# A change to a kernel

A Trainium2 kernel in raw Bass. Each change is traced through the code before it is run; then its result is given, and at the end why.

## The inputs

From the reference program:

~~~python
kernel_name = 'mk_macaron_d1_jaxref_r8_874bb7'
~~~

The reference program's inputs, by name, type and shape:

~~~text
L0_attn_x: float32 [4, 512, 128]
L0_attn_attn_W: float32 [128, 256]
L0_attn_attn_b: float32 [256]
L0_attn_freq_W: float32 [256, 64]
L0_attn_freq_b: float32 [64]
L0_attn_out_W: float32 [128, 128]
L0_attn_out_b: float32 [128]
L0_attn_proj_W: float32 [128, 128]
L0_attn_proj_b: float32 [128]
L0_attn_identity: float32 [128]
L0_ffn_norm_weight: float32 [128]
L0_ffn_router_w: float32 [8, 128]
L0_ffn_router_b: float32 [8]
L0_ffn_fc1_w: float32 [8, 512, 128]
L0_ffn_fc1_b: float32 [8, 512]
L0_ffn_fc2_w: float32 [8, 128, 512]
L0_ffn_fc2_b: float32 [8, 128]
~~~

## The kernel

This version passes the check below. Parts that the changes do not touch are left out, as marked.

~~~python
from contextlib import ExitStack
import numpy as np
import concourse.bass as bass
from concourse import mybir
BATCHES, SEQ, C = 4, 512, 128
P = 128
TOKENS = BATCHES * SEQ
TILES = TOKENS // P
TPB = SEQ // P
EXPERTS, FF = 8, 512
CAP = TOKENS // EXPERTS
FT = FF // P
CT = CAP // P
NF = 64
STEPS = (SEQ - 1).bit_length()
PAD = SEQ // 2
ROW = C + EXPERTS
BLOB = FF + FT * C + FT
LN_EPS, RMS_EPS, MM_EPS, GATE_EPS = 1e-5, 1e-5, 1e-6, 1e-9
PER_TURN = float(1.0 / (2.0 * np.pi))
ROUND = 1.5 * 2.0**23
TWO_PI = 6.283185
DIGITS = 8
SHIFTS = [26, 22, 18, 14, 10, 6, 2, 0]
SEGS = P // EXPERTS
ALU = mybir.AluOpType
ACT = mybir.ActivationFunctionType
F32 = mybir.dt.float32
BF16 = mybir.dt.bfloat16
I32 = mybir.dt.int32
U32 = mybir.dt.uint32
X = mybir.AxisListType.X
CF = {}
for _name, _width in (("ident", P), ("below", P), ("same", P), ("tile_of", TILES), ("slot", CAP), ("part", CT),
                      ("half", CT), ("parity", 2), ("third", 3), ("quarter", P), ("base", 2)):
    CF[_name] = (sum(w for _, w in CF.values()), _width)
CF_WIDTH = sum(w for _, w in CF.values())
def constant_tables():
    f = np.zeros((P, CF_WIDTH), np.float32)
    at = {k: slice(o, o + w) for k, (o, w) in CF.items()}
    p = np.arange(P)
    e, g = p // SEGS, p % SEGS
    f[:, at["ident"]] = np.eye(P)
    f[:, at["below"]] = (e[:, None] == e[None]) & (g[:, None] < g[None])
    f[:, at["same"]] = e[:, None] == e[None]
    f[:, at["tile_of"]] = g[:, None] == np.arange(TILES)[None]
    f[:, at["slot"]] = np.arange(CAP)[None]
    f[:, at["part"]] = p[:, None] + P * np.arange(CT)[None]
    f[:, at["half"]] = f[:, at["part"]] + 0.5
    f[:, at["parity"]] = (e % 2)[:, None] == np.arange(2)[None]
    f[:, at["third"]] = p[:, None] == np.arange(3)[None]
    f[:, at["quarter"]] = (np.arange(P) >= NF)[None] * 0.25
    f[:, at["base"]] = (g * P)[:, None] * f[:, at["parity"]]
    i = np.zeros((P, 2 * DIGITS), np.int32)
    for d, s in enumerate(SHIFTS):
        i[:, d] = g << s
        i[:, DIGITS + d] = s
    i[:, DIGITS - 1] = np.where(g < 4, g, 0x40000000)
    return f, i
class Chain:
    def __init__(self, eng, sem):
        self.eng, self.sem, self.n, self.base = eng, sem, 0, 0
    def mark(self, ins):
        ins.then_inc(self.sem, 1)
        self.n += 1
    def wait(self):
        self.eng.wait_ge(self.sem, self.base + self.n)
    def link(self, ins):
        self.mark(ins)
        self.wait()
def build(nc, x, attn_w, attn_b, freq_w, freq_b, out_w, out_b, proj_w, proj_b, identity,
          norm_w, router_wt, router_b, blob, fc2_b, const_f, const_i, out):
    ctx = ExitStack()
    with ctx:
        def sb(name, shape, dt=F32):
            return ctx.enter_context(nc.sbuf_tensor(name, shape, dt))
        def sem(name):
            return ctx.enter_context(nc.semaphore(name))
        rows_dram = [nc.dram_tensor(f"rows{k}", [TOKENS, ROW], F32, kind="Internal").ap() for k in range(2)]
        acc_dram = [nc.dram_tensor(f"acc{k}", [TOKENS, C], F32, kind="Internal").ap() for k in range(2)]
        cf = sb("cf", [P, CF_WIDTH])
        ci = sb("ci", [P, 2 * DIGITS], I32)
        def at_const(name):
            return CF[name][0], CF[name][0] + CF[name][1]
        def const(name):
            return cf[:, slice(*at_const(name))]
        ident = const("ident")
        xres = sb("xres", [P, TILES, C])
        normed = sb("normed", [P, TILES, ROW])
        stats = sb("stats", [P, TILES, 6])
        mv = sb("mv", [P, TILES, 2])
        newton = sb("newton", [P, 3, TILES])
        newton_b = sb("newton_b", [P, TILES])
        shift_by = sb("shift_by", [P, TILES])
        norm_col = sb("norm_col", [P, 1])
        router_sb = sb("router_sb", [P, EXPERTS])
        router_bias = sb("router_bias", [P, EXPERTS])
        normed_t = sb("normed_t", [P, 2, SEQ])
        logits = sb("logits", [P, TILES, EXPERTS])
        expd = sb("expd", [P, TILES, EXPERTS])
        tok_max = sb("tok_max", [P, TILES])
        tok_sum = sb("tok_sum", [P, TILES])
        tok_rec = sb("tok_rec", [P, TILES])
        prob_et = sb("prob_et", [P, EXPERTS, TILES])
        prob_wide = sb("prob_wide", [P, TILES, EXPERTS, SEGS])
        prefix = sb("prefix", [P, 1], I32)
        cand = sb("cand", [P, 1], I32)
        digit = sb("digit", [P, 1], I32)
        passing = sb("passing", [P, 1])
        enough = sb("enough", [P, 1], BF16)
        compared = sb("compared", [P, TOKENS], BF16)
        prob_t = sb("prob_t", [P, P])
        above = sb("above", [P, P])
        equal = sb("equal", [P, P])
        equal_rank = sb("equal_rank", [P, P])
        picked_eq = sb("picked_eq", [P, P])
        picked = sb("picked", [P, P])
        rank = sb("rank", [P, P])
        ranks_bf = sb("ranks_bf", [P, 2, P], BF16)
        tile_cnt = sb("tile_cnt", [P, 3])
        allowed = sb("allowed", [P, 1])
        picked_end = sb("picked_end", [P, 1])
        own = sb("own", [P, CAP])
        owner = sb("owner", [P, CAP], BF16)
        gates_t = sb("gates_t", [P, P])
        same_bf = sb("same_bf", [P, P], BF16)
        before = sb("before", [P, EXPERTS * CT, P], BF16)
# ... lines 128 to 141 left out
        zeros = sb("zeros", [P, TPB * C])
# ... lines 143 to 164 left out
        quad = ctx.enter_context(nc.psum_tensor("quad", [P, 4, SEQ], F32))
        bank = [ctx.enter_context(nc.psum_tensor(f"bank{i}", [P, SEQ], F32)) for i in range(4)]
        s_const = sem("s_const")
        s_x = [sem(f"s_x{b}") for b in range(BATCHES)]
        s_wts = sem("s_wts")
        s_zeros = sem("s_zeros")
        s_fc2_bias = sem("s_fc2_bias")
        s_expert = [sem(f"s_expert{e}") for e in range(EXPERTS)]
        s_pool = sem("s_pool")
        s_setup = sem("s_setup")
        s_attn_setup = sem("s_attn_setup")
        s_out = sem("s_out")
        s_dve = sem("s_dve")
        ffn = []
        for k in range(2):
            f = {}
            for n in ("normed", "normed_act", "shift", "norm_ps", "norm_t", "logit", "centred", "exp", "prob",
                      "prob_et", "prob_ps", "prob_t", "wide", "cand_ps", "enough", "digit_ps", "cnt", "cnt_ps",
                      "pcnt", "pcnt_ps", "owner", "rank_ps", "token_act", "token", "gates", "gsum_ps", "rows",
                      "take_ps", "take_t", "hid_ps", "hid", "y_ps", "y", "acc", "res",
                      *(f"taken{e}" for e in range(EXPERTS)),
                      *(f"back{b}" for b in range(BATCHES))):
                f[n] = sem(f"s{k}_{n}")
            ffn.append(f)
        a_shift = sem("a_shift")
        a_normed = sem("a_normed")
        a_normed_act = sem("a_normed_act")
        a_norm_ps = sem("a_norm_ps")
        a_norm_t = sem("a_norm_t")
        a_qv_ps = sem("a_qv_ps")
        a_qv = sem("a_qv")
        a_f = sem("a_f")
        a_turns = sem("a_turns")
        a_frac = sem("a_frac")
        a_waves = sem("a_waves")
        a_z = sem("a_z")
        a_qtok = sem("a_qtok")
        a_qt = sem("a_qt")
        a_q = sem("a_q")
        a_gated = sem("a_gated")
        a_proj = sem("a_proj")
        a_res = sem("a_res")
        block = ctx.enter_context(nc.Block())
        x_tiles = x.rearrange("b (t p) c -> p (b t) c", p=P)
        out_tiles = out.rearrange("b (t p) c -> p (b t) c", p=P)
        blob_e = blob.rearrange("(e p) n -> e p n", p=P)
        @block.sync
        def _(sp):
            for b in range(BATCHES):
                tiles = slice(b * TPB, (b + 1) * TPB)
                sp.dma_start(xres[:, tiles, :], x_tiles[:, tiles, :]).then_inc(s_x[b], 16)
            sp.dma_start(cf[:, :], const_f).then_inc(s_const, 16)
            sp.dma_start(ci[:, :], const_i).then_inc(s_const, 16)
            sp.dma_start(norm_col[:, :], norm_w.rearrange("(p a) -> p a", a=1)).then_inc(s_const, 16)
            sp.dma_start(router_sb[:, :], router_wt).then_inc(s_const, 16)
            sp.dma_start(router_bias[:, :], router_b.rearrange("(a e) -> a e", a=1).to_broadcast([P, EXPERTS]))\
              .then_inc(s_const, 16)
            sp.dma_start(attn_w_sb[:, :], attn_w).then_inc(s_wts, 16)
            sp.dma_start(attn_b_sb[:, :], attn_b).then_inc(s_wts, 16)
            sp.dma_start(freq_in[:, :, :], freq_w.rearrange("(h p) n -> p h n", p=P)).then_inc(s_wts, 16)
            sp.dma_start(out_w_sb[:, :], out_w).then_inc(s_wts, 16)
            sp.dma_start(proj_w_sb[:, :], proj_w).then_inc(s_wts, 16)
            sp.dma_start(ident_col[:, :], identity.rearrange("(p a) -> p a", a=1)).then_inc(s_wts, 16)
            for half in range(2):
                sp.dma_start(rows3[:, 0, half * NF:(half + 1) * NF],
                             freq_b.rearrange("(a n) -> a n", a=1).to_broadcast([3, NF])).then_inc(s_wts, 16)
            for n, b in enumerate((out_b, proj_b)):
                sp.dma_start(rows3[:, 1 + n, :], b.rearrange("(a n) -> a n", a=1).to_broadcast([3, C]))\
                  .then_inc(s_wts, 16)
            for k in range(2):
                f = ffn[k]
                sp.wait_ge(f["prob"], 1)
                sp.dma_start(rows_dram[k].rearrange("(t p) n -> p t n", p=P), normed[:, :, :]).then_inc(f["rows"], 16)
                if k == 0:
                    sp.dma_start(fc2_bias[:, :, :].rearrange("p e c -> p (e c)"),
                                 fc2_b.rearrange("(a e) c -> a (e c)", a=1).to_broadcast([P, EXPERTS * C]))\
                      .then_inc(s_fc2_bias, 16)
                    for e in range(EXPERTS):
                        sp.dma_start(weights[:, e, :], blob_e[e, :, :]).then_inc(s_expert[e], 16)
                sp.wait_ge(f["acc"], 16 * BATCHES + 32 * EXPERTS)
                for b in range(BATCHES):
                    tiles = slice(b * TPB, (b + 1) * TPB)
                    sp.dma_start(acc_sb[:, tiles, :], acc_dram[k].rearrange("(t p) c -> p t c", p=P)[:, tiles, :])\
                      .then_inc(f[f"back{b}"], 16)
            for b in range(BATCHES):
                tiles = slice(b * TPB, (b + 1) * TPB)
                sp.wait_ge(ffn[1]["res"], b + 1)
                sp.dma_start(out_tiles[:, tiles, :], xres[:, tiles, :]).then_inc(s_out, 16)
            sp.wait_ge(s_out, 16 * BATCHES)
        def attention_setup(chain):
            g = nc.gpsimd
            chain.eng.wait_ge(s_const, 16 * 5)
            chain.eng.wait_ge(s_wts, 16 * 10)
            g.tensor_copy(q[:, :, 0:PAD], ident_col[:, :].rearrange("p (a b) -> p a b", a=1)
                          .to_broadcast([P, BATCHES, PAD])).then_inc(s_attn_setup, 1)
            for d in range(2):
                g.tensor_scalar(freq_sb[:, :, d, :], freq_in[:, :, :], PER_TURN, None, ALU.mult)\
# ... lines 262 to 277 left out
        def _(pool):
            chain = Chain(pool, s_pool)
            nc.gpsimd.memset(zeros[:, :], 0.0).then_inc(s_zeros, 1)
            nc.gpsimd.memset(ones3[:, :], 1.0).then_inc(s_setup, 1)
            pool.wait_ge(s_zeros, 1)
            for k in range(2):
                for b in range(BATCHES):
                    pool.dma_start(acc_dram[k].rearrange("(p t) c -> p (t c)", p=P)[:, b * TPB * C:(b + 1) * TPB * C],
                                   zeros[:, :]).then_inc(ffn[k]["acc"], 16)
            attention_setup(chain)
            def gather(f, k, e):
                pool.wait_ge(f["token"], e // 2 + 1)
                for c in range(CT):
                    n = e * CT + c
                    nc.gpsimd.indirect_dma_start(
                        out=taken[:, e, c, :], out_offset=None, in_=rows_dram[k],
                        in_offset=bass.IndirectOffsetOnAxis(ap=token_i[:, n:n + 1], axis=0))\
                      .then_inc(f[f"taken{e}"], 16)
            def scatter(f, k, e):
                pool.wait_ge(f["acc"], 16 * BATCHES + 32 * e)
                pool.wait_ge(f["y"], e + 1)
                for c in range(CT):
                    n = e * CT + c
                    nc.gpsimd.indirect_dma_start(
                        out=acc_dram[k], out_offset=bass.IndirectOffsetOnAxis(ap=token_i[:, n:n + 1], axis=0),
                        in_=y_gated[:, e % 4, c, :], in_offset=None, compute_op=ALU.add).then_inc(f["acc"], 16)
            for k in range(2):
                f = ffn[k]
                pool.wait_ge(f["rows"], 16)
                ahead = EXPERTS
                for e in range(ahead):
                    gather(f, k, e)
                for e in range(EXPERTS):
                    scatter(f, k, e)
                    if e + ahead < EXPERTS:
                        gather(f, k, e + ahead)
        @block.scalar
        def _(act):
            def normalise_odd(b, ready):
                for g in range(b * TPB + 1, (b + 1) * TPB, 2):
                    ins = nc.scalar.activation(normed[:, g, 0:C], xres[:, g, :], ACT.Identity,
                                               bias=shift_by[:, g:g + 1], scale=newton[:, 1, g:g + 1])
                ins.then_inc(ready, 1)
            def ffn_act(k):
                f = ffn[k]
                nc.scalar.preload_act_table(ACT.Exp)
                act.wait_ge(f["shift"], 1)
                normalise_odd(0, f["normed_act"])
                normalise_odd(1, f["normed_act"])
                if k == 0:
                    act.wait_ge(s_const, 16 * 5)
                for b in range(BATCHES):
                    act.wait_ge(f["norm_ps"], b + 1)
                    if b >= 2:
                        act.wait_ge(f["logit"], b - 1)
                    nc.scalar.activation(normed_t[:, b % 2, :], bank[b % 2][:, :], ACT.Copy, scale=norm_col[:, 0:1])\
                      .then_inc(f["norm_t"], 1)
                    if b < 2:
                        normalise_odd(b + 2, f["normed_act"])
                act.wait_ge(f["centred"], 1)
                nc.scalar.activation(expd[:, :, :], logits[:, :, :], ACT.Exp).then_inc(f["exp"], 1)
                act.wait_ge(f["prob"], 1)
                for b in range(BATCHES):
                    tiles = slice(b * TPB, (b + 1) * TPB)
                    nc.scalar.activation(
                        prob_wide[:, tiles, :, :],
                        normed[:, tiles, C:ROW].rearrange("p t (e a) -> p t e a", a=1)
                        .to_broadcast([P, TPB, EXPERTS, SEGS]), ACT.Copy).then_inc(f["wide"], 1)
                act.wait_ge(f["prob_ps"], 1)
                nc.scalar.activation(prob_t[:, :], bank[0][:, 0:P], ACT.Copy).then_inc(f["prob_t"], 1)
                act.wait_ge(f["rank_ps"], 4)
                for m in range(2 * CT):
                    n = TILES - 2 * CT + m
                    nc.scalar.activation(before[:, n, 0:P - 1], quad[:, 3, m * P:(m + 1) * P - 1], ACT.Sign,
                                         bias=const("half")[:, m % CT:m % CT + 1], scale=-1.0,
                                         accum_out=token_in[:, n:n + 1])
                nc.scalar.activation(token_f[:, TILES - 2 * CT:TILES],
                                     quad[:, 3, :].rearrange("p (m t) -> p m t", t=P)[:, :, P - 1], ACT.Copy)\
                    .then_inc(f["token_act"], 1)
                for e in range(EXPERTS):
                    for half in range(2):
                        act.wait_ge(f["hid_ps"], 2 * e + half + 1)
                        for t in range(2):
                            ft = 2 * half + t
# ... lines 362 to 366 left out
            nc.scalar.preload_act_table(ACT.Sin)
            act.wait_ge(a_shift, 1)
            normalise_odd(0, a_normed_act)
            normalise_odd(1, a_normed_act)
            for b in range(BATCHES):
                act.wait_ge(a_norm_ps, b + 1)
                if b >= 2:
                    act.wait_ge(a_qv_ps, b - 1)
                nc.scalar.activation(normed_t[:, b % 2, :], bank[b % 2][:, :], ACT.Copy).then_inc(a_norm_t, 1)
                if b < 2:
                    normalise_odd(b + 2, a_normed_act)
                act.wait_ge(a_qv_ps, b + 1)
                nc.scalar.activation(q[:, b, PAD:PAD + SEQ], bank[2][:, :], ACT.Identity,
                                     bias=attn_b_sb[:, 0:1])
                nc.scalar.activation(v[:, b, :], bank[3][:, :], ACT.Identity,
                                     bias=attn_b_sb[:, 1:2]).then_inc(a_qv, 1)
            def copy_q(b, u):
                act.wait_ge(a_qt, u + 1)
                nc.scalar.activation(q[:, b, PAD:PAD + SEQ], bank[b % 2][:, :], ACT.Copy).then_inc(a_q, 1)
            def sines(b, u):
                act.wait_ge(a_frac, u + 1)
                nc.scalar.activation(waves[:, b % 2, :], frac[:, b % 2, :], ACT.Sin, scale=-TWO_PI)\
                  .then_inc(a_waves, 1)
            def whole_turns(b, u):
                act.wait_ge(a_f, u + 1)
                nc.scalar.activation(turns[:, b % 2, :], quad[:, b % 2, :], ACT.Copy, bias=ROUND).then_inc(a_turns, 1)
            for u in range(BATCHES):
                if u >= 3:
# ... lines 395 to 411 left out
        def _(dve):
            chain = Chain(dve, s_dve)
            link = chain.link
            def token_stats(b):
                for g in range(b * TPB, (b + 1) * TPB):
                    chain.mark(nc.vector.bn_stats(stats[:, g, :], xres[:, g, :]))
                chain.wait()
                for g in range(b * TPB, (b + 1) * TPB):
                    chain.mark(nc.vector.bn_aggr(mv[:, g, :], stats[:, g, :]))
            def inverse_root(mul, add, ready):
                val, y, y2 = newton[:, 0, :], newton[:, 1, :], newton[:, 2, :]
                link(nc.vector.tensor_scalar(val, mv[:, :, 1], mul, add, ALU.mult, ALU.add))
                link(nc.vector.tensor_scalar(y.bitcast(I32), val.bitcast(I32), -0.5, 1597463007.0,
                                             ALU.mult, ALU.add))
                for _ in range(3):
                    link(nc.vector.tensor_tensor(y2, y, y, ALU.mult))
                    link(nc.vector.scalar_tensor_tensor(newton_b[:, :], y2, -0.5, val, ALU.mult, ALU.mult))
                    link(nc.vector.scalar_tensor_tensor(y, newton_b[:, :], 1.5, y, ALU.add, ALU.mult))
                nc.vector.scalar_tensor_tensor(shift_by[:, :], mv[:, :, 0], -1.0, y, ALU.mult, ALU.mult)\
                    .then_inc(ready, 1)
            def normalise_even(ready):
                for b in range(BATCHES):
                    for g in range(b * TPB, (b + 1) * TPB, 2):
                        ins = nc.vector.tensor_scalar(normed[:, g, 0:C], xres[:, g, :], mv[:, g, 0:1],
                                                      newton[:, 1, g:g + 1], ALU.subtract, ALU.mult)
                    ins.then_inc(ready, 1)
            def over_tiles(a):
                return a.rearrange("p (t a) -> p t a", a=1).to_broadcast([P, TILES, EXPERTS])
            def ffn_dve(k):
                f = ffn[k]
                chain.wait()
                inverse_root(1.0 + RMS_EPS, LN_EPS * RMS_EPS, f["shift"])
                normalise_even(f["normed"])
                dve.wait_ge(f["logit"], BATCHES)
                link(nc.vector.tensor_tensor(
                    logits[:, :, :], bank[2][:, 0:P].rearrange("p (t e) -> p t e", e=EXPERTS),
                    router_bias[:, :].rearrange("p (a e) -> p a e", a=1).to_broadcast([P, TILES, EXPERTS]), ALU.add))
                link(nc.vector.tensor_reduce(tok_max[:, :], logits[:, :, :], X, ALU.max))
                nc.vector.tensor_tensor(logits[:, :, :], logits[:, :, :], over_tiles(tok_max[:, :]),
                                        ALU.subtract).then_inc(f["centred"], 1)
                dve.wait_ge(f["exp"], 1)
                link(nc.vector.tensor_reduce(tok_sum[:, :], expd[:, :, :], X, ALU.add))
                link(nc.vector.reciprocal(tok_rec[:, :], tok_sum[:, :]))
                nc.vector.tensor_tensor(normed[:, :, C:ROW], expd[:, :, :], over_tiles(tok_rec[:, :]),
                                        ALU.mult).then_inc(f["prob"], 1)
                nc.vector.tensor_tensor(
                    prob_et[:, :, :], expd[:, :, :].rearrange("p t e -> p e t"),
                    tok_rec[:, :].rearrange("p (a t) -> p a t", a=1).to_broadcast([P, EXPERTS, TILES]),
                    ALU.mult).then_inc(f["prob_et"], 1)
                link(nc.vector.memset(prefix[:, :], 0))
                dve.wait_ge(f["cand_ps"], 1)
                link(nc.vector.tensor_tensor(cand[:, :], prefix[:, :], ci[:, 0:1], ALU.bitwise_or))
                for d in range(DIGITS):
                    link(nc.vector.tensor_scalar(compared[:, :], quad[:, :, :].rearrange("p a b -> p (a b)"),
                                                 cand[:, :].bitcast(F32), None, ALU.is_ge, ALU.add,
                                                 accum_out=passing[:, :]))
                    nc.vector.tensor_scalar(enough[:, :], passing[:, :], float(CAP), None, ALU.is_ge)\
                        .then_inc(f["enough"], 1)
                    last = d == DIGITS - 1
                    if not last:
                        link(nc.vector.tensor_tensor(cand[:, :], prefix[:, :], ci[:, d + 1:d + 2], ALU.bitwise_or))
                    dve.wait_ge(f["digit_ps"], d + 1)
                    link(nc.vector.tensor_scalar(digit[:, :], bank[1][:, 0:1], -1.0, None, ALU.add))
                    shift = ci[:, DIGITS + d:DIGITS + d + 1]
                    if not last:
                        chain.mark(nc.vector.scalar_tensor_tensor(cand[:, :], digit[:, :], shift, cand[:, :],
                                                                  ALU.logical_shift_left, ALU.bitwise_or))
                    link(nc.vector.scalar_tensor_tensor(prefix[:, :], digit[:, :], shift, prefix[:, :],
                                                        ALU.logical_shift_left, ALU.bitwise_or))
                thr = prefix[:, :].bitcast(F32)
                dve.wait_ge(f["prob_t"], 1)
                chain.mark(nc.vector.tensor_scalar(above[:, :], prob_t[:, :], thr, None, ALU.is_gt, ALU.add,
                                                   accum_out=tile_cnt[:, 0:1]))
                nc.vector.tensor_scalar(equal[:, :], prob_t[:, :], thr, None, ALU.is_equal, ALU.add,
                                        accum_out=tile_cnt[:, 1:2]).then_inc(f["cnt"], 1)
                dve.wait_ge(f["cnt"], 1)
                link(nc.vector.tensor_tensor_scan(equal_rank[:, :], equal[:, :], equal[:, :], 0.0,
                                                  ALU.add, ALU.bypass))
                dve.wait_ge(f["cnt_ps"], 1)
                link(nc.vector.tensor_scalar(allowed[:, :], bank[1][:, 8:9], -1.0, float(CAP), ALU.mult, ALU.add))
                link(nc.vector.tensor_tensor(allowed[:, :], allowed[:, :], bank[1][:, 9:10], ALU.subtract))
                link(nc.vector.scalar_tensor_tensor(picked_eq[:, :], equal_rank[:, :], allowed[:, :], equal[:, :],
                                                    ALU.is_le, ALU.mult))
                nc.vector.scalar_tensor_tensor(picked[:, :], picked_eq[:, :], 1.0, above[:, :], ALU.mult, ALU.add,
                                               accum_out=tile_cnt[:, 2:3]).then_inc(f["pcnt"], 1)
                dve.wait_ge(f["pcnt"], 1)
                nc.vector.tensor_tensor(gates_t[:, :], prob_t[:, :], picked[:, :], ALU.mult).then_inc(f["gates"], 1)
                link(nc.vector.tensor_tensor_scan(rank[:, :], picked[:, :], picked[:, :], 0.0, ALU.add, ALU.bypass))
                dve.wait_ge(f["pcnt_ps"], 1)
                first_slot = bank[1][:, 16:17]
                for par in range(2):
# ... lines 503 to 506 left out
                nc.vector.scalar_tensor_tensor(owner[:, :], const("slot"), first_slot, own[:, :],
                                               ALU.is_ge, ALU.mult).then_inc(f["owner"], 1)
                for n in range(4):
                    cols = slice(4 * n, 4 * n + 4)
                    if n < 3:
                        dve.wait_ge(f["rank_ps"], n + 1)
                        ranks = quad[:, n, :].rearrange("p (m t) -> p m t", t=P)
                        chain.mark(nc.vector.tensor_copy(token_f[:, cols], ranks[:, :, P - 1]))
                        for m in range(2 * CT):
                            chain.mark(nc.vector.tensor_scalar(
                                before[:, 4 * n + m, 0:P - 1], ranks[:, m, 0:P - 1],
                                const("part")[:, m % CT:m % CT + 1], None,
                                ALU.is_le, ALU.add, accum_out=token_in[:, 4 * n + m:4 * n + m + 1]))
                        chain.wait()
                    else:
                        dve.wait_ge(f["token_act"], 1)
                        link(nc.vector.tensor_scalar(token_in[:, cols], token_in[:, cols], 0.5, (P - 1) / 2,
                                                     ALU.mult, ALU.add))
                    nc.vector.tensor_tensor(token_i[:, cols], token_f[:, cols], token_in[:, cols],
                                            ALU.add).then_inc(f["token"], 1)
                dve.wait_ge(f["gsum_ps"], 1)
                link(nc.vector.tensor_scalar(gate_cap[:, :], bank[3][:, 0:TILES], GATE_EPS, None, ALU.max))
                link(nc.vector.reciprocal(gate_rec[:, :], gate_cap[:, :]))
                link(nc.vector.tensor_scalar(gate_sum[:, :], gate_rec[:, :], 0.5, None, ALU.mult))
                def evacuate(e):
                    dve.wait_ge(f["take_ps"], e + 1)
                    nc.vector.tensor_scalar(taken_t[:, e % 2, :], bank[e % 2][:, 0:CAP], norm_col[:, 0:1], None,
                                            ALU.mult).then_inc(f["take_t"], 1)
                def output(e):
                    dve.wait_ge(f["y_ps"], e + 1)
                    if e >= 4:
                        dve.wait_ge(f["acc"], 16 * BATCHES + 32 * (e - 3))
                    link(nc.vector.tensor_tensor(
                        y_sum[:, e % 2, :, :], bank[2 + e % 2][:, 0:CAP].rearrange("p (a c) -> p a c", a=CT),
                        fc2_bias[:, e, :].rearrange("p (a c) -> p a c", a=1).to_broadcast([P, CT, C]), ALU.add))
                    for c in range(CT):
                        ins = nc.vector.tensor_scalar(y_gated[:, e % 4, c, :], y_sum[:, e % 2, c, :],
                                                      taken[:, e, c, C + e:C + e + 1], None, ALU.mult)
                    ins.then_inc(f["y"], 1)
                if k == 0:
                    dve.wait_ge(s_fc2_bias, 16)
                evacuate(0)
                for e in range(1, EXPERTS):
# ... lines 550 to 554 left out
            def residual(k, b):
                f = ffn[k]
                dve.wait_ge(f[f"back{b}"], 16)
                for g in range(b * TPB, (b + 1) * TPB):
                    ins = nc.vector.scalar_tensor_tensor(xres[:, g, :], acc_sb[:, g, :], gate_sum[:, g:g + 1],
                                                         xres[:, g, :], ALU.mult, ALU.add)
                    if g < (b + 1) * TPB - 1:
                        chain.mark(ins)
                ins.then_inc(f["res"], 1)
                dve.wait_ge(f["res"], b + 1)
            for b in range(BATCHES):
                dve.wait_ge(s_x[b], 16)
                token_stats(b)
            dve.wait_ge(s_const, 16 * 5)
            nc.vector.tensor_copy(ranks_bf[:, :, P - 1], const("base"))
            nc.vector.tensor_copy(same_bf[:, :], const("same")).then_inc(s_setup, 1)
            ffn_dve(0)
            for b in range(BATCHES):
                residual(0, b)
                token_stats(b)
            chain.wait()
            inverse_root(1.0, LN_EPS, a_shift)
            normalise_even(a_normed)
            def fractions(b, u, first=False):
                dve.wait_ge(a_turns, u + 1)
                if not first:
                    dve.wait_ge(a_waves, u - 1)
                nc.vector.scalar_tensor_tensor(frac[:, b % 2, :], turns[:, b % 2, :], -ROUND, quad[:, b % 2, :],
                                               ALU.add, ALU.subtract).then_inc(a_frac, 1)
            def unit_norm(b, u, first=False):
                z = quad[:, 2 + b % 2, :].rearrange("p (t c) -> p t c", c=C)
                dve.wait_ge(a_z, u + 1)
                link(nc.vector.tensor_reduce(z_max[:, b % 2, :], z, X, ALU.max, apply_absolute_value=True))
                link(nc.vector.tensor_scalar(z_max[:, b % 2, :], z_max[:, b % 2, :], MM_EPS, None, ALU.add))
                link(nc.vector.reciprocal(z_rec[:, b % 2, :], z_max[:, b % 2, :]))
                if not first:
                    dve.wait_ge(a_qt, u - 1)
                nc.vector.tensor_tensor(
                    q_tok[:, b % 2, :, :], z,
                    z_rec[:, b % 2, :].rearrange("p (t a) -> p t a", a=1).to_broadcast([P, TPB, C]),
                    ALU.mult).then_inc(a_qtok, 1)
            for u in range(BATCHES):
                fractions(u, u, first=u < 2)
# ... lines 598 to 610 left out
            def add_projected(b):
                dve.wait_ge(a_proj, b + 1)
                link(nc.vector.tensor_tensor(
                    xres[:, b * TPB:(b + 1) * TPB, :], bank[2 + b % 2][:, :].rearrange("p (t c) -> p t c", c=C),
                    xres[:, b * TPB:(b + 1) * TPB, :], ALU.add))
                token_stats(b)
            for b in range(BATCHES):
                dve.wait_ge(a_q, units - BATCHES + b + 1)
                if b >= 2:
                    dve.wait_ge(a_proj, b - 1)
                nc.vector.tensor_tensor(gated[:, b % 2, :], q[:, b, PAD:PAD + SEQ], v[:, b, :],
                                        ALU.mult).then_inc(a_gated, 1)
                if b >= 1:
                    add_projected(b - 1)
# ... lines 625 to 629 left out
        def _(pe):
            def transposes(b, ready, ps_free=None):
                for t in range(TPB):
                    ins = nc.tensor.transpose(bank[b % 2][:, t * P:(t + 1) * P], normed[:, b * TPB + t, 0:C], ident)
                ins.then_inc(ready, 1)
            def ffn_pe(k):
                f = ffn[k]
                def logit_tiles(b):
                    pe.wait_ge(f["norm_t"], b + 1)
                    for t in range(TPB):
                        g = b * TPB + t
                        ins = nc.tensor.matmul(bank[2][:, g * EXPERTS:(g + 1) * EXPERTS],
                                               normed_t[:, b % 2, t * P:(t + 1) * P], router_sb[:, :],
                                               start=True, stop=True)
                    ins.then_inc(f["logit"], 1)
                for b in range(BATCHES):
                    pe.wait_ge(f["normed"], b + 1)
                    pe.wait_ge(f["normed_act"], b + 1)
                    transposes(b, f["norm_ps"])
                    if b >= 1:
                        logit_tiles(b - 1)
                logit_tiles(BATCHES - 1)
                pe.wait_ge(f["prob_et"], 1)
                nc.tensor.transpose(bank[0][:, 0:P], prob_et[:, :, :].rearrange("p e t -> p (e t)"), ident)\
                    .then_inc(f["prob_ps"], 1)
                for b in range(BATCHES):
                    pe.wait_ge(f["wide"], b + 1)
                    for t in range(TPB):
                        ins = nc.tensor.transpose(quad[:, b, t * P:(t + 1) * P],
                                                  prob_wide[:, b * TPB + t, :, :].rearrange("p e j -> p (e j)"), ident)
                ins.then_inc(f["cand_ps"], 1)
                for d in range(DIGITS):
                    pe.wait_ge(f["enough"], d + 1)
                    nc.tensor.matmul(bank[1][:, 0:1], same_bf[:, :], enough[:, :], start=True, stop=True)\
                        .then_inc(f["digit_ps"], 1)
                pe.wait_ge(f["cnt"], 1)
                nc.tensor.matmul(bank[1][:, 8:9], const("same"), tile_cnt[:, 0:1], start=True, stop=True)
                nc.tensor.matmul(bank[1][:, 9:10], const("below"), tile_cnt[:, 1:2], start=True, stop=True)\
                    .then_inc(f["cnt_ps"], 1)
                pe.wait_ge(f["pcnt"], 1)
                nc.tensor.matmul(bank[1][:, 16:17], const("below"), tile_cnt[:, 2:3], start=True, stop=True)\
                    .then_inc(f["pcnt_ps"], 1)
                pe.wait_ge(f["gates"], 1)
                nc.tensor.matmul(bank[3][:, 0:TILES], gates_t[:, :], const("tile_of"), start=True, stop=True)\
                    .then_inc(f["gsum_ps"], 1)
                pe.wait_ge(f["owner"], 1)
                for e in range(EXPERTS):
                    quarter = slice(32 * (e // 2), 32 * (e // 2) + 32)
# ... lines 678 to 684 left out
                def take(e):
                    pe.wait_ge(f[f"taken{e}"], 32)
                    for c in range(CT):
                        ins = nc.tensor.transpose(bank[e % 2][:, c * P:(c + 1) * P], taken[:, e, c, 0:C], ident)
                    ins.then_inc(f["take_ps"], 1)
                def fc1(e):
                    pe.wait_ge(f["take_t"], e + 1)
                    if k == 0:
                        pe.wait_ge(s_expert[e], 16)
                    for ft in range(FT):
                        ins = nc.tensor.matmul(quad[:, 2 * (e % 2) + ft // 2, (ft % 2) * CAP:(ft % 2 + 1) * CAP],
                                               weights[:, e, ft * P:(ft + 1) * P], taken_t[:, e % 2, :],
                                               start=True, stop=True)
                        if ft % 2:
                            ins.then_inc(f["hid_ps"], 1)
                def fc2(e):
                    if e >= 2:
                        pe.wait_ge(f["y"], e - 1)
                    for c in range(CT):
                        for ft in range(FT):
                            if c == 0 and ft % 2 == 0:
                                pe.wait_ge(f["hid"], 2 * e + ft // 2 + 1)
                            ins = nc.tensor.matmul(bank[2 + e % 2][:, c * P:(c + 1) * P],
                                                   hidden[:, e % 2, ft, c * P:(c + 1) * P],
                                                   weights[:, e, FF + ft * C:FF + (ft + 1) * C],
                                                   start=ft == 0, stop=ft == FT - 1)
                    ins.then_inc(f["y_ps"], 1)
# ... lines 712 to 734 left out
            def phases(b, u, shift, first=False):
# ... lines 736 to 745 left out
                nc.tensor.matmul(f_ps, freq_sb[:, 0, :, :].rearrange("p d n -> p (d n)"),
                                 q[:, b, bass.ds(PAD - shift, SEQ)], start=False, stop=False)
                nc.tensor.matmul(f_ps, bias3[:, 0, :], ones3[:, :], start=False, stop=True).then_inc(a_f, 1)
            def row_bias(dst, which):
                nc.tensor.matmul(dst, ones3[:, 0:P], bias3[:, which:which + 1, :].to_broadcast([3, TPB, C]),
                                 start=True, stop=False)
            def scanned(b, u, first=False):
                pe.wait_ge(a_waves, u + 1)
                if not first:
                    pe.wait_ge(a_qtok, u - 1)
                z_ps = quad[:, 2 + b % 2, :]
                for t in range(TPB):
                    nc.tensor.matmul(z_ps[:, t * P:(t + 1) * P], waves[:, b % 2, t * P:(t + 1) * P], out_w_sb[:, :],
                                     start=t == 0, stop=False, skip_group_check=True)
                nc.tensor.matmul(z_ps, ones3[:, 0:P], bias3[:, 1:2, :].to_broadcast([3, TPB, C]),
                                 start=False, stop=True, skip_group_check=True).then_inc(a_z, 1)
            def back(b, u, first=False):
                pe.wait_ge(a_qtok, u + 1)
                if not first:
                    pe.wait_ge(a_q, u - 1)
                for t in range(TPB):
                    ins = nc.tensor.transpose(bank[b % 2][:, t * P:(t + 1) * P], q_tok[:, b % 2, t, :], ident)
                ins.then_inc(a_qt, 1)
# ... lines 769 to 786 left out
            for b in range(BATCHES):
# ... lines 788 to 792 left out
                nc.tensor.matmul(p_ps, ones3[:, 0:P], bias3[:, 2:3, :].to_broadcast([3, TPB, C]),
                                 start=False, stop=True, skip_group_check=True).then_inc(a_proj, 1)
            ffn_pe(1)
_INS = ["x", "attn_w", "attn_b", "freq_w", "freq_b", "out_w", "out_b", "proj_w", "proj_b", "identity",
        "norm_w", "router_wt", "router_b", "blob", "fc2_b", "const_f", "const_i"]
def kernel(L0_attn_x, L0_attn_attn_W, L0_attn_attn_b, L0_attn_freq_W, L0_attn_freq_b, L0_attn_out_W, L0_attn_out_b,
# ... lines 799 to 806 left out
        fc1_b.reshape(EXPERTS, FT, P).transpose(0, 2, 1)], axis=2).reshape(EXPERTS * P, BLOB)
# ... lines 808 to 813 left out
    for name, a in zip(_INS, data):
        a = np.ascontiguousarray(a)
        arrays[f"in_{name}"] = a
        args.append(nc.dram_tensor(f"in_{name}", a.shape, mybir.dt.from_np(a.dtype), kind="ExternalInput").ap())
    out = nc.dram_tensor("out", (BATCHES, SEQ, C), F32, kind="ExternalOutput").ap()
# ... lines 819 to 822 left out
~~~

## The check

Each version is built for the chip and then run in the instruction-level simulator with its race detector on. The run must end, and the outputs must be finite and agree with the reference within bounds. A version can fail by a data race, a semaphore race, a deadlock, NaN or inf, wrong values, a read of memory that it has not written, or a refusal by the build. The simulator fills memory that was never written with NaN and refuses most reads of bytes that still belong to an earlier tile.

## Change 1, to the kernel above

~~~diff
--- before.py
+++ after.py
@@ -20,8 +20,11 @@
 PER_TURN = float(1.0 / (2.0 * np.pi))
 ROUND = 1.5 * 2.0**23
 TWO_PI = 6.283185
-DIGITS = 8
-SHIFTS = [26, 22, 18, 14, 10, 6, 2, 0]
+SHIFTS = [26, 22, 18, 14, 10, 6, 2]
+DIGITS = len(SHIFTS)
+LOW = 3
+SIGN_TILES = 8
+SIGN_SCALE = 2.0**60
 SEGS = P // EXPERTS
 ALU = mybir.AluOpType
 ACT = mybir.ActivationFunctionType
@@ -51,11 +54,11 @@
     f[:, at["third"]] = p[:, None] == np.arange(3)[None]
     f[:, at["quarter"]] = (np.arange(P) >= NF)[None] * 0.25
     f[:, at["base"]] = (g * P)[:, None] * f[:, at["parity"]]
-    i = np.zeros((P, 2 * DIGITS), np.int32)
+    i = np.zeros((P, 2 * DIGITS + 1 + LOW), np.int32)
     for d, s in enumerate(SHIFTS):
         i[:, d] = g << s
         i[:, DIGITS + d] = s
-    i[:, DIGITS - 1] = np.where(g < 4, g, 0x40000000)
+    i[:, 2 * DIGITS + 1:] = np.arange(1, LOW + 1)[None]
     return f, i
 class Chain:
     def __init__(self, eng, sem):
@@ -79,7 +82,7 @@
         rows_dram = [nc.dram_tensor(f"rows{k}", [TOKENS, ROW], F32, kind="Internal").ap() for k in range(2)]
         acc_dram = [nc.dram_tensor(f"acc{k}", [TOKENS, C], F32, kind="Internal").ap() for k in range(2)]
         cf = sb("cf", [P, CF_WIDTH])
-        ci = sb("ci", [P, 2 * DIGITS], I32)
+        ci = sb("ci", [P, 2 * DIGITS + 1 + LOW], I32)
         def at_const(name):
             return CF[name][0], CF[name][0] + CF[name][1]
         def const(name):
@@ -106,9 +109,18 @@
         prefix = sb("prefix", [P, 1], I32)
         cand = sb("cand", [P, 1], I32)
         digit = sb("digit", [P, 1], I32)
+        cand_neg = sb("cand_neg", [P, 1])
         passing = sb("passing", [P, 1])
+        prob_odd = sb("prob_odd", [P, SIGN_TILES, EXPERTS], I32)
+        signs = sb("signs", [P, SIGN_TILES * P], BF16)
+        sign_sum = sb("sign_sum", [P, 1])
+        needed = sb("needed", [P, 1])
+        cand_low = sb("cand_low", [P, LOW], I32)
+        low_cnt = sb("low_cnt", [P, LOW])
+        low_ok = sb("low_ok", [P, LOW])
+        low_sum = sb("low_sum", [P, 1])
         enough = sb("enough", [P, 1], BF16)
-        compared = sb("compared", [P, TOKENS], BF16)
+        compared = sb("compared", [P, TOKENS - SIGN_TILES * P], BF16)
         prob_t = sb("prob_t", [P, P])
         above = sb("above", [P, P])
         equal = sb("equal", [P, P])
@@ -175,11 +187,12 @@
         s_attn_setup = sem("s_attn_setup")
         s_out = sem("s_out")
         s_dve = sem("s_dve")
+        s_act = sem("s_act")
         ffn = []
         for k in range(2):
             f = {}
             for n in ("normed", "normed_act", "shift", "norm_ps", "norm_t", "logit", "centred", "exp", "prob",
-                      "prob_et", "prob_ps", "prob_t", "wide", "cand_ps", "enough", "digit_ps", "cnt", "cnt_ps",
+                      "prob_et", "prob_ps", "prob_t", "wide", "odd", "cand_ps", "cand_neg", "needed", "low", "low_ps", "enough", "digit_ps", "cnt", "cnt_ps",
                       "pcnt", "pcnt_ps", "owner", "rank_ps", "token_act", "token", "gates", "gsum_ps", "rows",
                       "take_ps", "take_t", "hid_ps", "hid", "y_ps", "y", "acc", "res",
                       *(f"taken{e}" for e in range(EXPERTS)),
@@ -204,6 +217,8 @@
         a_gated = sem("a_gated")
         a_proj = sem("a_proj")
         a_res = sem("a_res")
+        own_tiles = TILES - SIGN_TILES
+        WIDE_PARTS = [(t, t + TPB) for t in range(0, TILES, TPB)]
         block = ctx.enter_context(nc.Block())
         x_tiles = x.rearrange("b (t p) c -> p (b t) c", p=P)
         out_tiles = out.rearrange("b (t p) c -> p (b t) c", p=P)
@@ -313,6 +328,7 @@
                         gather(f, k, e + ahead)
         @block.scalar
         def _(act):
+            chain = Chain(act, s_act)
             def normalise_odd(b, ready):
                 for g in range(b * TPB + 1, (b + 1) * TPB, 2):
                     ins = nc.scalar.activation(normed[:, g, 0:C], xres[:, g, :], ACT.Identity,
@@ -337,14 +353,26 @@
                 act.wait_ge(f["centred"], 1)
                 nc.scalar.activation(expd[:, :, :], logits[:, :, :], ACT.Exp).then_inc(f["exp"], 1)
                 act.wait_ge(f["prob"], 1)
-                for b in range(BATCHES):
-                    tiles = slice(b * TPB, (b + 1) * TPB)
+                for t0, t1 in WIDE_PARTS:
+                    if t0 < own_tiles:
+                        src = normed[:, t0:t1, C:ROW]
+                    else:
+                        act.wait_ge(f["odd"], 1)
+                        src = prob_odd[:, t0 - own_tiles:t1 - own_tiles, :].bitcast(F32)
                     nc.scalar.activation(
-                        prob_wide[:, tiles, :, :],
-                        normed[:, tiles, C:ROW].rearrange("p t (e a) -> p t e a", a=1)
-                        .to_broadcast([P, TPB, EXPERTS, SEGS]), ACT.Copy).then_inc(f["wide"], 1)
+                        prob_wide[:, t0:t1, :, :],
+                        src.rearrange("p t (e a) -> p t e a", a=1)
+                        .to_broadcast([P, t1 - t0, EXPERTS, SEGS]), ACT.Copy).then_inc(f["wide"], 1)
                 act.wait_ge(f["prob_ps"], 1)
                 nc.scalar.activation(prob_t[:, :], bank[0][:, 0:P], ACT.Copy).then_inc(f["prob_t"], 1)
+                act.wait_ge(f["cand_ps"], 1)
+                for d in range(DIGITS):
+                    act.wait_ge(f["cand_neg"], d + 1)
+                    chain.link(nc.scalar.activation(
+                        signs[:, :], quad[:, :, :].rearrange("p a b -> p (a b)")[:, own_tiles * P:TOKENS], ACT.Sign,
+                        bias=cand_neg[:, 0:1], scale=SIGN_SCALE, accum_out=sign_sum[:, :]))
+                    nc.scalar.activation(needed[:, :], sign_sum[:, :], ACT.Copy, scale=-0.5,
+                                         bias=float(CAP - SIGN_TILES * P / 2)).then_inc(f["needed"], 1)
                 act.wait_ge(f["rank_ps"], 4)
                 for m in range(2 * CT):
                     n = TILES - 2 * CT + m
@@ -458,28 +486,47 @@
                     prob_et[:, :, :], expd[:, :, :].rearrange("p t e -> p e t"),
                     tok_rec[:, :].rearrange("p (a t) -> p a t", a=1).to_broadcast([P, EXPERTS, TILES]),
                     ALU.mult).then_inc(f["prob_et"], 1)
+                dve.wait_ge(f["prob"], 1)
+                nc.vector.tensor_tensor(
+                    prob_odd[:, :, :], normed[:, own_tiles:TILES, C:ROW].bitcast(I32),
+                    ci[:, 2 * DIGITS + 1:2 * DIGITS + 2].rearrange("p (a b) -> p a b", b=1)
+                    .to_broadcast([P, SIGN_TILES, EXPERTS]), ALU.bitwise_or).then_inc(f["odd"], 1)
                 link(nc.vector.memset(prefix[:, :], 0))
                 dve.wait_ge(f["cand_ps"], 1)
                 link(nc.vector.tensor_tensor(cand[:, :], prefix[:, :], ci[:, 0:1], ALU.bitwise_or))
                 for d in range(DIGITS):
-                    link(nc.vector.tensor_scalar(compared[:, :], quad[:, :, :].rearrange("p a b -> p (a b)"),
-                                                 cand[:, :].bitcast(F32), None, ALU.is_ge, ALU.add,
-                                                 accum_out=passing[:, :]))
-                    nc.vector.tensor_scalar(enough[:, :], passing[:, :], float(CAP), None, ALU.is_ge)\
+                    nc.vector.tensor_scalar(cand_neg[:, :], cand[:, :].bitcast(F32), -SIGN_SCALE, None, ALU.mult)\
+                        .then_inc(f["cand_neg"], 1)
+                    link(nc.vector.tensor_scalar(
+                        compared[:, :], quad[:, :, :].rearrange("p a b -> p (a b)")[:, 0:own_tiles * P],
+                        cand[:, :].bitcast(F32), None, ALU.is_ge, ALU.add, accum_out=passing[:, :]))
+                    dve.wait_ge(f["needed"], d + 1)
+                    nc.vector.tensor_scalar(enough[:, :], passing[:, :], needed[:, :], None, ALU.is_ge)\
                         .then_inc(f["enough"], 1)
                     last = d == DIGITS - 1
                     if not last:
                         link(nc.vector.tensor_tensor(cand[:, :], prefix[:, :], ci[:, d + 1:d + 2], ALU.bitwise_or))
                     dve.wait_ge(f["digit_ps"], d + 1)
-                    link(nc.vector.tensor_scalar(digit[:, :], bank[1][:, 0:1], -1.0, None, ALU.add))
+                    link(nc.vector.tensor_scalar(digit[:, :], bank[1][:, 0:1], -1.0, 0.0, ALU.add, ALU.max))
                     shift = ci[:, DIGITS + d:DIGITS + d + 1]
                     if not last:
                         chain.mark(nc.vector.scalar_tensor_tensor(cand[:, :], digit[:, :], shift, cand[:, :],
                                                                   ALU.logical_shift_left, ALU.bitwise_or))
                     link(nc.vector.scalar_tensor_tensor(prefix[:, :], digit[:, :], shift, prefix[:, :],
                                                         ALU.logical_shift_left, ALU.bitwise_or))
+                link(nc.vector.tensor_tensor(cand_low[:, :], prefix[:, 0:1].to_broadcast([P, LOW]),
+                                             ci[:, 2 * DIGITS + 1:2 * DIGITS + 1 + LOW], ALU.bitwise_or))
+                dve.wait_ge(f["prob_t"], 1)
+                for n in range(LOW):
+                    ins = nc.vector.tensor_scalar(above[:, :], prob_t[:, :], cand_low[:, n:n + 1].bitcast(F32), None,
+                                                  ALU.is_ge, ALU.add, accum_out=low_cnt[:, n:n + 1])
+                    ins.then_inc(f["low"], 1)
+                dve.wait_ge(f["low_ps"], 1)
+                link(nc.vector.tensor_scalar(low_ok[:, :], bank[1][:, 24:24 + LOW], float(CAP), None,
+                                             ALU.is_ge, ALU.add, accum_out=low_sum[:, :]))
+                link(nc.vector.tensor_copy(digit[:, :], low_sum[:, :]))
+                link(nc.vector.tensor_tensor(prefix[:, :], digit[:, :], prefix[:, :], ALU.bitwise_or))
                 thr = prefix[:, :].bitcast(F32)
-                dve.wait_ge(f["prob_t"], 1)
                 chain.mark(nc.vector.tensor_scalar(above[:, :], prob_t[:, :], thr, None, ALU.is_gt, ALU.add,
                                                    accum_out=tile_cnt[:, 0:1]))
                 nc.vector.tensor_scalar(equal[:, :], prob_t[:, :], thr, None, ALU.is_equal, ALU.add,
@@ -652,16 +699,19 @@
                 pe.wait_ge(f["prob_et"], 1)
                 nc.tensor.transpose(bank[0][:, 0:P], prob_et[:, :, :].rearrange("p e t -> p (e t)"), ident)\
                     .then_inc(f["prob_ps"], 1)
-                for b in range(BATCHES):
-                    pe.wait_ge(f["wide"], b + 1)
-                    for t in range(TPB):
-                        ins = nc.tensor.transpose(quad[:, b, t * P:(t + 1) * P],
-                                                  prob_wide[:, b * TPB + t, :, :].rearrange("p e j -> p (e j)"), ident)
+                for n, (t0, t1) in enumerate(WIDE_PARTS):
+                    pe.wait_ge(f["wide"], n + 1)
+                    for t in range(t0, t1):
+                        ins = nc.tensor.transpose(quad[:, t // TPB, (t % TPB) * P:(t % TPB + 1) * P],
+                                                  prob_wide[:, t, :, :].rearrange("p e j -> p (e j)"), ident)
                 ins.then_inc(f["cand_ps"], 1)
                 for d in range(DIGITS):
                     pe.wait_ge(f["enough"], d + 1)
                     nc.tensor.matmul(bank[1][:, 0:1], same_bf[:, :], enough[:, :], start=True, stop=True)\
                         .then_inc(f["digit_ps"], 1)
+                pe.wait_ge(f["low"], LOW)
+                nc.tensor.matmul(bank[1][:, 24:24 + LOW], const("same"), low_cnt[:, :], start=True, stop=True)\
+                    .then_inc(f["low_ps"], 1)
                 pe.wait_ge(f["cnt"], 1)
                 nc.tensor.matmul(bank[1][:, 8:9], const("same"), tile_cnt[:, 0:1], start=True, stop=True)
                 nc.tensor.matmul(bank[1][:, 9:10], const("below"), tile_cnt[:, 1:2], start=True, stop=True)\
~~~

### Trace

1. Diff by hunk.
- Constants: `SHIFTS` drops 0, `DIGITS`=7, `LOW`=3, `SIGN_TILES`=8, `SIGN_SCALE`=2^60. `ci` is now 18 columns.
- New SBUF: `cand_neg`, `prob_odd`, `signs`, `sign_sum`, `needed`, `cand_low`, `low_cnt`, `low_ok`, `low_sum`. `compared` shrinks to 1024 columns.
- Semaphores: `s_act`, and per k `odd`, `cand_neg`, `needed`, `low`, `low_ps`. Names `own_tiles`=8 and four `WIDE_PARTS`.
- ACT: `chain`, the wide copies read `prob_odd` for tiles 8..15, and a Sign loop reads quad banks 2 and 3.
- DVE: `prob_odd`, `cand_neg`, half-width count, comparison with `needed`, clamp of `digit`, the low-bits stage.
- PE: transposes by `WIDE_PARTS`, and a matmul into bank[1] columns 24..26.

2. Columns of `ci`. Columns 0..6 hold g<<s and 7..13 hold s. Column 14 is zero and unused; `i[:, 2 * DIGITS + 1:]` fills 15, 16, 17 with 1, 2, 3. `prob_odd` uses column 15, value 1. The low stage uses 15:18. The largest read in the loop is `ci[:, d + 1]` with d=5, column 6; shifts end at column 13. SBUF and the generator both have width 18. The lines of `kernel` that pass the table are left out.

3. Does dropping the last digit lose bits? SEGS is 16, so each digit covers 4 bits: 26..29 down to 2..5. Bits 0 and 1 remain, found by the low stage. The maximum probability pattern 0x3F800000 needs nothing above bit 29. Covered.

4. Is `x | 1` compared with the candidate equivalent to `x >= cand`? Every candidate has bits 0 and 1 clear. If x >= cand, then x|1 > cand. If x < cand, then x <= cand-1, which is odd, so x|1 <= cand-1. The Sign input is thus never zero. Scaling by 2^60 is exact for x and cand; values are at most about 1.5·2^60, and the difference of two distinct floats remains nonzero. The Trainium skill gives the affine as one fp32 fused step. For cand=0 and x>0 the sign is +1.

5. Count arithmetic. Over 1024 columns, count = (sum+1024)/2. The needed remainder is 256 - sum/2 - 512; code has `scale=-0.5` and bias `CAP - 1024/2` = -256. Equal. The sum is even, so `needed` is an integer. If `needed` is negative, `passing >= needed` holds, which is right. The accumulator is fp32 with a bf16 main output, the form `before` already takes.

6. Wide copies. Parts are (0,4), (4,8), (8,12), (12,16). At t0=8, ACT waits `odd`>=1 and reads `prob_odd[:, 0:4]`; at 12, `[:, 4:8]`. DVE writes `prob_odd` after `dve.wait_ge(f["prob"], 1)`, so its own write to `normed` has completed. `wide` reaches 4 and PE waits 1, 2, 3, 4. PE destination `quad[:, t // TPB, ...]` gives tile 8 bank 2 offset 0 and tile 15 bank 3 offset 384. ACT's `[own_tiles * P:TOKENS]` is precisely banks 2 and 3; DVE's half is banks 0 and 1.

7. PSUM collision between ACT and DVE in the loop? Different banks, as just computed. PE writes bank[1], another tensor; DVE reads it only after `digit_ps`, and PE's next write follows the next `enough`, behind the `link` on the read. Later rank writes into quad follow `owner`, issued by DVE after `needed`=7, so ACT's last Sign is complete.

8. Round d=0. DVE links `cand`, writes `cand_neg` (sem 1), links the count, waits `needed`>=1. ACT waits `cand_ps` and `cand_neg`>=1, links Sign on `s_act`, then Copy raises `needed` to 1. DVE writes `enough`; PE raises `digit_ps` to 1. DVE forms `cand`, `digit`, then marks `cand` and links `prefix`; this link also covers the marked one. Round 3: `cand_neg`=4, `needed`=4, same shape. Last, d=6: no new `cand`; `prefix` is linked.

9. Reuse across rounds. Could `cand_neg` be overwritten while Sign reads it? DVE has passed `needed` d+1, which follows a completed Sign. Could `sign_sum` be rewritten under the Copy? Next Sign waits for `cand_neg` d+2, which follows DVE's wait for that Copy. `needed` is read by `enough`; DVE waits `digit_ps`, and PE waited `enough`, before the next `cand_neg`. `enough` itself is protected by `digit_ps`. `signs` is ordered by `chain.link`. The ACT chain keeps counting: 7 after k=0, 14 after k=1, with a sole incrementer.

10. Queue order and deadlock. ACT does wide, `prob_t`, then the loop; PE does `prob_ps`, transposes, `cand_ps`, digits; DVE issues `prob_et` and `odd` before blocking on `cand_ps`. No ring of waits. PE then waits `low`>=3 before `cnt`, matching DVE's order.

11. Low stage. `cand_low` is linked before its three scalar reads. `prob_t` is awaited just before, so moving that wait costs nothing to the later uses. Three counts go to separate `low_cnt` columns, each raising `low`. Partition e*16+t of `prob_t` is summed by `same` over an expert's 16 partitions, so bank[1][:, 24:27] holds full counts, exact in fp32. The counts fall with n, so the number of passes equals the two-bit digit. `low_sum`, `digit`, `prefix` are all linked. This gives the largest pattern with at least 256 entries, as before.

12. Question: all three write the whole of `above` without a wait between. Nobody reads these values. They are on one engine; the Trainium skill describes the VectorE queue as strict FIFO, with the next op held until the pipe empties for the output hazard, though it warns that this is no fence for a following read. Only writes follow here. The fourth write, which is read, comes after `low_ps`, which needs `low`=3. A residual doubt about detector strictness remains.

13. Operands and space. The `needed` pointer scalar is [P,1] fp32 in SBUF; one PSUM input per DVE op; bitwise ops have int32 on all sides; all start at partition 0. The 2048 bytes of `signs` are offset by `compared`; net growth is a few hundred bytes. Semaphores named in print come to about 144 of the 256 on the core, of which some are reserved.

14. In the second FFN, k=1 uses fresh per-k semaphores. `prob_odd` and `prob_wide` are rewritten after the k=0 readers finished, through `cand_ps`. `low_cnt` readers finished before `low_ps`.

15. No fault follows from the printed lines. The riskiest access is the concurrent ACT read of quad beside DVE, closed by the bank split and `dve.wait_ge(f["needed"], d + 1)`; the repeated scratch write to `above` is second. The forecast is a pass.

Verdict before the run: it passes the check (chance of passing: 85 in 100).

### Result

The version failed with a data race.

~~~text
RaceCondition: Single-core race (core 0)
WRITE(above) without proper synchronization with prior op WRITE(above) which is DVE instruction #113, but this WRITE is only synchronized with DVE instructions through #112.
Prior Instruction I-906 : DVE TensorScalarPtr wait:S[s0_prob_t]>=1 out=[dt.float32@above_set:[[128, 128], [1, 128]], dt.float32@low_cnt_set:[[3, 128], [1, 1]]] in=[dt.float32@prob_t_set:[[128, 128], [1, 128]], dt.float32@cand_low_set:[[3, 128], [1, 1]]] op0=AluOpType.is_ge reverse0=False op1=AluOpType.add reverse1=False apply_transpose=False is_tensor_scalar_addr=False is_scalar_tensor_tensor=False is_tensor_tensor_scan=False negate_second_output=False  update:S[s0_low]++1
Current Instruction I-907 : DVE TensorScalarPtr out=[dt.float32@above_set:[[128, 128], [1, 128]], dt.float32@low_cnt_set+1:[[3, 128], [1, 1]]] in=[dt.float32@prob_t_set:[[128, 128], [1, 128]], dt.float32@cand_low_set+1:[[3, 128], [1, 1]]] op0=AluOpType.is_ge reverse0=False op1=AluOpType.add reverse1=False apply_transpose=False is_tensor_scalar_addr=False is_scalar_tensor_tensor=False is_tensor_tensor_scan=False negate_second_output=False  update:S[s0_low]++1
~~~

## Trying a fix

The message sets two VectorE writes of `above` against each other: I-906, DVE instruction #113, with accumulator output `low_cnt` column 0, and I-907, with column 1, which is synchronized only through #112. They are passes n=0 and n=1 of the added `for n in range(LOW)`. Each pass raises `f["low"]`, but DVE waits on nothing between passes; only PE waits for `LOW`. Step 12 saw the repeated write and let it pass on queue order, which the detector does not count as completion. Pass n=2 repeats the slip. DVE needs a completion wait after each pass, and `f["low"]` already counts those completions. The wait also orders the later linked write of `above`. The rewritten `compared` is covered by `link`, and `signs` by `chain.link`, so neither needs a mend.

~~~diff
--- before.py
+++ after.py
@@ -522,4 +522,5 @@
                                                   ALU.is_ge, ALU.add, accum_out=low_cnt[:, n:n + 1])
                     ins.then_inc(f["low"], 1)
+                    dve.wait_ge(f["low"], n + 1)
                 dve.wait_ge(f["low_ps"], 1)
                 link(nc.vector.tensor_scalar(low_ok[:, :], bank[1][:, 24:24 + LOW], float(CAP), None,
~~~

Each pass finishes before the next writes `above`, since DVE alone raises `f["low"]` and waits for 1, 2 and 3 in turn. PE still sees 3, no later increment was needed for an earlier wait, and no space is added. The semaphore is separate for each k. What remains is a second fault hidden behind the first, in the later low stage, the numbers or the second FFN; the recount finds none, so a pass is likely. Chance of passing: 88 in 100.

The patched version passed the check.

The run confirms that waiting on `f["low"]` after each pass clears the race, and that no other fault showed in the simulator; the patched version was not run on a chip. It cures the fault and gives up the freedom to issue the three counts back to back. The third wait adds nothing, since `low_ps` already needs all three. The "later linked write of `above`" is in fact only marked: `chain.mark(nc.vector.tensor_scalar(above[:, :]`.

## Why change 1 failed

The deciding rule comes from the race message: on VectorE, an overwrite of the same bytes needs an observed completion of the earlier write, and queue order is not enough. Before the change, `above` had one write per FFN, so no such wait was needed within an FFN.

By the code only the checker objects. Nothing reads `above` between the scratch writes, and the `is_gt` write follows `low_ps`. The patch orders the scratch writes but changes no value that is read. No chip run was made of the failing version.

The trace in hindsight. Step 12 found the exact place and closed it wrongly. It relied on the strict FIFO queue and the pipeline drain, and on "Only writes follow here". That argues that the values are harmless. It does not supply the completion wait that the race check asks for. The Trainium skill's VectorE page calls the drain a start-to-start gap and adds that an instruction that is not held starts earlier, so it did not establish write order either.

The printed code showed the pattern beforehand: `compared` is rewritten every round only after a `link`, which the read of `passing` needs as well, and the `Chain` class turns same-engine completions into waits. Step 15 then ranked this write second and forecast a pass. The count of 144 semaphores in step 13 holds, and the patched version adds none.

To carry over. When raw Bass code reuses a scratch output on VectorE, look for a wait or an explicit drain before the next write that covers the previous write's completion, directly or through another engine, even if nobody reads the scratch. An increment that only another engine waits on does not order the two writes for the race detector unless the writing engine waits in turn for something that follows that wait.
